# Attention output path reworked to handle two head quads per PSUM accumulation, with start-up DMA and warm-up reordering

A Trainium2 kernel in raw Bass, reviewed for correctness before it was run.

## The reference

~~~python
import numpy as np
import jax
import jax.numpy as jnp
def _softmax(x, axis=-1):
    return jax.nn.softmax(x, axis=axis)
def _gelu(x):
    return jax.nn.gelu(x, approximate=True)
def _silu(x):
    return jax.nn.silu(x)
def _sigmoid(x):
    return jax.nn.sigmoid(x)
def _layernorm(x, axis=-1, eps=1e-05):
    m = jnp.mean(x, axis=axis, keepdims=True)
    v = jnp.var(x, axis=axis, keepdims=True)
    return (x - m) / jnp.sqrt(v + eps)
def _scatter_add(tgt, idx, src, axis=0):
    return tgt.at[idx].add(src)
def _segment_sum(src, seg, n):
    return jax.ops.segment_sum(src, seg, n)
kernel_name = 'mk_adaln_d1_jaxref_r8_6120d9'
def setup_inputs(seed: int=0):
    np.random.seed(seed)
    _w = jnp.asarray
    def _L0_attn_setup():
        import jax, jax.numpy as jnp
        import numpy as np
        import math
        D_MODEL = 128
        N_HEADS = 16
        D_K = D_MODEL // N_HEADS
        MAX_REL = 128
        def _rel_bias_matrix(rel_bias, seq_len):
            pos = jnp.arange(seq_len)
            rel = pos[:, None] - pos[None, :]
            idx = jnp.clip(rel, -MAX_REL, MAX_REL) + MAX_REL
            return rel_bias[:, idx]
        key = jax.random.key(seed)
        ks = jax.random.split(key, 10)
        B, S = (2, 256)
        std = 1.0 / math.sqrt(D_MODEL)
        inp = {'x': jax.random.normal(ks[0], (B, S, D_MODEL), dtype=jnp.float32), 'Wq': jax.random.normal(ks[1], (D_MODEL, D_MODEL), dtype=jnp.float32) * std, 'bq': jnp.zeros((D_MODEL,), dtype=jnp.float32), 'Wk': jax.random.normal(ks[2], (D_MODEL, D_MODEL), dtype=jnp.float32) * std, 'bk': jnp.zeros((D_MODEL,), dtype=jnp.float32), 'Wv': jax.random.normal(ks[3], (D_MODEL, D_MODEL), dtype=jnp.float32) * std, 'bv': jnp.zeros((D_MODEL,), dtype=jnp.float32), 'Wo': jax.random.normal(ks[4], (D_MODEL, D_MODEL), dtype=jnp.float32) * std, 'bo': jnp.zeros((D_MODEL,), dtype=jnp.float32), 'rel_bias': jax.random.normal(ks[5], (N_HEADS, 2 * MAX_REL + 1), dtype=jnp.float32) * 0.02}
        return inp
    _L0_attn_in = _L0_attn_setup()
    def _L0_ffn_setup():
        import jax, jax.numpy as jnp
        import numpy as np
        B, S, D, H, E = (4, 256, 128, 512, 8)
        EPS = 1e-12
        def _wn(v, g):
            n = jnp.sqrt(jnp.sum(v * v, axis=-1, keepdims=True))
            return v / jnp.maximum(n, EPS) * g[:, None]
        key = jax.random.key(seed)
        ks = jax.random.split(key, 8)
        return {'x': jax.random.normal(ks[0], (B, S, D), dtype=jnp.float32), 'gate_v': jax.random.normal(ks[1], (E, D), dtype=jnp.float32), 'gate_g': jnp.ones((E,), dtype=jnp.float32), 'gate_b': jnp.zeros((E,), dtype=jnp.float32), 'w1_v': jax.random.normal(ks[2], (E, H, D), dtype=jnp.float32), 'w1_g': jnp.ones((E, H), dtype=jnp.float32), 'b1': jnp.zeros((E, H), dtype=jnp.float32), 'w2_v': jax.random.normal(ks[3], (E, D, H), dtype=jnp.float32), 'w2_g': jnp.ones((E, D), dtype=jnp.float32), 'b2': jnp.zeros((E, D), dtype=jnp.float32)}
    _L0_ffn_in = _L0_ffn_setup()
    _L0_c = _w((lambda *s: np.random.randn(*s).astype(np.float32) * 0.05)(8, 128))
    _L0_wmod = _w((lambda *s: np.random.randn(*s).astype(np.float32) * 0.05)(128, 6 * 128) * 128 ** (-0.5))
    _d = {'L0_attn_x': _L0_attn_in['x'], 'L0_attn_Wq': _L0_attn_in['Wq'], 'L0_attn_bq': _L0_attn_in['bq'], 'L0_attn_Wk': _L0_attn_in['Wk'], 'L0_attn_bk': _L0_attn_in['bk'], 'L0_attn_Wv': _L0_attn_in['Wv'], 'L0_attn_bv': _L0_attn_in['bv'], 'L0_attn_Wo': _L0_attn_in['Wo'], 'L0_attn_bo': _L0_attn_in['bo'], 'L0_attn_rel_bias': _L0_attn_in['rel_bias'], 'L0_ffn_gate_v': _L0_ffn_in['gate_v'], 'L0_ffn_gate_g': _L0_ffn_in['gate_g'], 'L0_ffn_gate_b': _L0_ffn_in['gate_b'], 'L0_ffn_w1_v': _L0_ffn_in['w1_v'], 'L0_ffn_w1_g': _L0_ffn_in['w1_g'], 'L0_ffn_b1': _L0_ffn_in['b1'], 'L0_ffn_w2_v': _L0_ffn_in['w2_v'], 'L0_ffn_w2_g': _L0_ffn_in['w2_g'], 'L0_ffn_b2': _L0_ffn_in['b2'], 'L0_c': _L0_c, 'L0_wmod': _L0_wmod}
    _x0 = _d['L0_attn_x']
    _d['L0_attn_x'] = jax.random.normal(jax.random.fold_in(jax.random.key(seed), 1), (8, 256, 128), dtype=_x0.dtype)
    del _x0
    return _d
def reference(L0_attn_x, L0_attn_Wq, L0_attn_bq, L0_attn_Wk, L0_attn_bk, L0_attn_Wv, L0_attn_bv, L0_attn_Wo, L0_attn_bo, L0_attn_rel_bias, L0_ffn_gate_v, L0_ffn_gate_g, L0_ffn_gate_b, L0_ffn_w1_v, L0_ffn_w1_g, L0_ffn_b1, L0_ffn_w2_v, L0_ffn_w2_g, L0_ffn_b2, L0_c, L0_wmod):
    def _L0_attn_ref(x, Wq, bq, Wk, bk, Wv, bv, Wo, bo, rel_bias):
        import jax, jax.numpy as jnp
        import numpy as np
        import math
        D_MODEL = 128
        N_HEADS = 16
        D_K = D_MODEL // N_HEADS
        MAX_REL = 128
        def _rel_bias_matrix(rel_bias, seq_len):
            pos = jnp.arange(seq_len)
            rel = pos[:, None] - pos[None, :]
            idx = jnp.clip(rel, -MAX_REL, MAX_REL) + MAX_REL
            return rel_bias[:, idx]
        B, S, _ = x.shape
        def proj(W, b):
            y = x @ W.T + b
            return y.reshape(B, S, N_HEADS, D_K).transpose(0, 2, 1, 3)
        Q, K, V = (proj(Wq, bq), proj(Wk, bk), proj(Wv, bv))
        scores = jnp.einsum('bhqd,bhkd->bhqk', Q, K) / math.sqrt(D_K)
        scores = scores + _rel_bias_matrix(rel_bias, S)[None]
        attn = jax.nn.softmax(scores, axis=-1)
        out = jnp.einsum('bhqk,bhkd->bhqd', attn, V)
        out = out.transpose(0, 2, 1, 3).reshape(B, S, D_MODEL)
        return out @ Wo.T + bo
    def _L0_ffn_ref(x, gate_v, gate_g, gate_b, w1_v, w1_g, b1, w2_v, w2_g, b2):
        import jax, jax.numpy as jnp
        import numpy as np
        B, S, D, H, E = (4, 256, 128, 512, 8)
        EPS = 1e-12
        def _wn(v, g):
            n = jnp.sqrt(jnp.sum(v * v, axis=-1, keepdims=True))
            return v / jnp.maximum(n, EPS) * g[:, None]
        b, s, d = x.shape
        xf = x.reshape(-1, d)
        gw = _wn(gate_v, gate_g)
        gates = jax.nn.softmax(xf @ gw.T + gate_b, axis=-1)
        top_k = min(2, E)
        _, top_idx = jax.lax.top_k(gates, top_k)
        out = jnp.zeros_like(xf)
        for i in range(E):
            mask = jnp.any(top_idx == i, axis=1).astype(xf.dtype)[:, None]
            xm = xf * mask
            W1 = _wn(w1_v[i], w1_g[i])
            h = xm @ W1.T + b1[i]
            h = h * jax.nn.sigmoid(h)
            W2 = _wn(w2_v[i], w2_g[i])
            out = out + mask * (h @ W2.T + b2[i])
        return out.reshape(b, s, d)
    x = L0_attn_x
    mod = (_silu(L0_c) @ L0_wmod).reshape(L0_c.shape[0], 6, 1, -1)
    sa, ca, ga, sb, cb, gb = (mod[:, 0], mod[:, 1], mod[:, 2], mod[:, 3], mod[:, 4], mod[:, 5])
    ga = (2 * (ga >= 0) - 1) * jnp.maximum(jnp.abs(ga), 0.25)
    gb = (2 * (gb >= 0) - 1) * jnp.maximum(jnp.abs(gb), 0.25)
    h = _layernorm(x, axis=-1) * (1 + ca) + sa
    x = x + ga * _L0_attn_ref(h, L0_attn_Wq, L0_attn_bq, L0_attn_Wk, L0_attn_bk, L0_attn_Wv, L0_attn_bv, L0_attn_Wo, L0_attn_bo, L0_attn_rel_bias)
    h = _layernorm(x, axis=-1) * (1 + cb) + sb
    x = x + gb * _L0_ffn_ref(h, L0_ffn_gate_v, L0_ffn_gate_g, L0_ffn_gate_b, L0_ffn_w1_v, L0_ffn_w1_g, L0_ffn_b1, L0_ffn_w2_v, L0_ffn_w2_g, L0_ffn_b2)
    return x
_drawn_inputs = setup_inputs
def setup_inputs(seed=0):
    import zlib
    import numpy as np
    out = dict(_drawn_inputs(seed))
    spreads = {'L0_attn_bq': (0.0, 0.463),
     'L0_attn_bk': (0.0, 2.0),
     'L0_attn_bv': (0.0, 0.1),
     'L0_attn_bo': (0.0, 0.1),
     'L0_ffn_gate_g': (1.0, 0.2),
     'L0_ffn_gate_b': (0.0, 0.1),
     'L0_ffn_w1_g': (1.0, 0.2),
     'L0_ffn_b1': (0.0, 0.365),
     'L0_ffn_w2_g': (1.0, 0.2),
     'L0_ffn_b2': (0.0, 0.1)}
    factors = {'L0_attn_rel_bias': 27.344}
    for name, (base, spread) in spreads.items():
        noise = np.random.default_rng([zlib.crc32(name.encode()), seed]).standard_normal(out[name].shape)
        drawn = base * np.exp(spread * noise) if base else spread * noise
        out[name] = jnp.asarray(drawn.astype(out[name].dtype))
    for name, factor in factors.items():
        out[name] = (out[name] * factor).astype(out[name].dtype)
    return out
~~~

## The kernel before

This version passed the check below.

Parts that the change does not touch are left out, as marked.

~~~python
from contextlib import ExitStack
import concourse.bass as bass
from concourse import mybir
F32 = mybir.dt.float32
F32R = mybir.dt.float32r
U32 = mybir.dt.uint32
ALU = mybir.AluOpType
ACT = mybir.ActivationFunctionType
AX = mybir.AxisListType
P = 128
LN_EPS = 1e-5
NORM_EPS = 1e-12
GATE_FLOOR = 0.25
LOG_SMALLEST = -104.0
def at_least(engine, semaphore, count):
    if not isinstance(count, int) or count > 0:
        engine.wait_ge(semaphore, count)
def counted(engine, count):
    if not isinstance(count, int):
        engine.compute_val(count)
    return count
def column_places(B, E, HC):
# ... lines 23 to 26 left out
        at += n
    return places, at
def adaln_block_kernel(nc, x, w_in_out, columns, rel_ext, gate_v, gate_g, gate_b, w1_v, w1_in_hid, w2_v,
                       w2_hid_out, wmod, out):
    B, S, D = x.shape
    H = rel_ext.shape[0]
    DK = D // H
    E, HID, _ = w1_v.shape
    QT = S // P
    TILES = B * QT
    HT = 4
    QUADS = H // HT
    REP = P // (HT * DK)
    HC = HID // P
    GROUP = 512
    GT = GROUP // P
    GB = GROUP // S
    GROUPS = B * S // GROUP
    BW = S + P
    SCORE_SCALE = float(DK) ** -0.5
    assert D == P and S == 2 * P and HT * DK * REP == P and B == E and E == 8
    places, COLS = column_places(B, E, HC)
    C_C, C_BQ, C_BK, C_BV, C_BO = (places[name] for name in ("c", "bq", "bk", "bv", "bo"))
    C_B1, C_W1G, C_W2G, C_B2 = (places[name] for name in ("b1", "w1_g", "w2_g", "b2"))
    with ExitStack() as ctx:
        def sb(name, shape, dt=F32):
            return ctx.enter_context(nc.sbuf_tensor(name, shape, dt))
        def sem(name):
            return ctx.enter_context(nc.semaphore(name))
        bank = [ctx.enter_context(nc.psum_tensor(f"bank{i}", [P, 512], F32)) for i in range(8)]
        score_bank, turned_bank = bank[0:2], bank[2:4]
        pv_bank, ot_bank, front_bank, tail_bank = bank[4:8]
        stack_bank = (front_bank, tail_bank)
        ident = sb("ident", [P, P])
# ... lines 61 to 70 left out
        band = sb("band", [P, H, BW])
        x_sb = sb("x_sb", [P, TILES, D])
        stats = sb("stats", [P, QT, 6])
        mean_var = sb("mean_var", [P, QT, 2])
        rstd = sb("rstd", [P, QT])
        minus_half = sb("minus_half", [P, GT])
        half = sb("half", [P, 8])
        normed = sb("normed", [P, QT, D])
        h_t = sb("h_t", [P, S])
        qk = sb("qk", [P, 2, S])
        qk_hi = sb("qk_hi", [P, 2, S], F32R)
        qk_lo = sb("qk_lo", [P, 2, S], F32R)
        stack = sb("stack", [P, QUADS, 2, S], F32R)
        v_wide = sb("v_wide", [P, QT, H, 32])
        ZR = 4
        z = sb("z", [P, ZR, QT, S])
        z_max = sb("z_max", [P, ZR, QT])
        w = sb("w", [P, ZR, QT, S])
        PR = 8
        probs = sb("probs", [P, PR, QT, S])
        o_sb = sb("o_sb", [P, S])
        recip = sb("recip", [P, QT, HT])
        attn = sb("attn", [P, QT, D])
        attn_t = sb("attn_t", [P, S])
        gated_t = sb("gated_t", [P, S])
        w1_raw = sb("w1_raw", [P, HC, D])
        w2_raw = sb("w2_raw", [P, HID])
        squares = sb("squares", [P, HID])
        norm_sq = sb("norm_sq", [P, 8])
        norm = sb("norm", [P, 8])
        norm_scale = sb("norm_scale", [P, 2, 8])
        w1_t = sb("w1_t", [P, HID])
        w2_t = sb("w2_t", [P, HC, D])
        w_scale = sb("w_scale", [P, E, HC + 1])
# ... lines 105 to 107 left out
        w2_lo = sb("w2_lo", [P, E, HC, D], F32R)
        gate_rows = sb("gate_rows", [E, D])
        gate_g_col = sb("gate_g_col", [E, 1])
        gate_b_row = sb("gate_b_row", [P, E])
        gate_sq = sb("gate_sq", [E, D])
        gate_norm = sb("gate_norm", [E, 4])
# ... lines 114 to 126 left out
        mask_rows = nc.dram_tensor("mask_rows", [E, GROUP], F32, kind="Internal").ap()
# ... lines 128 to 130 left out
        HR = 4
# ... lines 132 to 244 left out
        CLOSING = 3
        def batches(engine, head_step):
            for h in range(H):
                head_step(0, h, True, False, True)
            with engine.Fori(1, B - 1) as b:
                for h in range(H):
                    head_step(b, h, True, True, True)
            for h in range(H):
                head_step(B - 1, h, True, True, False)
            for h in range(CLOSING):
                head_step(B, h, False, True, False)
        N1 = E * HC
        HALF_E = E // 2
        LAG = 3
        def parts(whole):
            n = GROUP if whole else GROUP // 2
            return [(i, slice(i * n, (i + 1) * n)) for i in range(GROUP // n)]
        def groups(engine, step):
            step(0, True, False, True)
            with engine.Fori(1, GROUPS - 1) as g:
                step(g, True, True, True)
            step(GROUPS - 1, True, True, False)
            step(GROUPS, False, True, False)
        @block.sync
        def _(sp):
            sp.dma_start(cols[:, :], columns).then_inc(s_cols, 16)
            sp.dma_start(x_sb[:, 0:QT, :], x_dram[:, 0:QT, :]).then_inc(s_x[0], 16)
            sp.dma_start(wmod_sb[:, :], wmod).then_inc(s_wmod, 16)
            sp.dma_start(w_t[:, :, :], w_in_out).then_inc(s_w, 16)
            sp.dma_start(x_sb[:, QT:TILES, :], x_dram[:, QT:TILES, :]).then_inc(s_x[1], 16)
            def load_band(g):
                sp.dma_start(band[:, HT * g:HT * (g + 1), :], band_dram(g)).then_inc(s_band[g], 16)
            def load_expert(e):
                sp.dma_start(w1_raw[:, :, :], w1_dram[:, bass.ds(e * HC, HC), :]).then_inc(s_exp_w, 16)
                sp.dma_start(w2_raw[:, :], w2_dram[:, bass.ds(e, 1), :]).then_inc(s_exp_w, 16)
            def load_expert_t(e):
                sp.dma_start(w1_t[:, :].unsqueeze(1), w1_t_dram[:, bass.ds(e, 1), :]).then_inc(s_exp_t, 16)
                sp.dma_start(w2_t[:, :, :], w2_t_dram[:, bass.ds(e * HC, HC), :]).then_inc(s_exp_t, 16)
            load_band(0)
            load_expert(0)
            for g in range(1, QUADS):
                load_band(g)
            load_expert_t(0)
            with sp.Fori(1, E) as e:
                sp.wait_ge(s_sq, (HC + 1) * e)
                load_expert(e)
                sp.wait_ge(s_w1l, e)
                sp.wait_ge(s_w2l, e)
                load_expert_t(e)
            def spread_masks(g):
                first = isinstance(g, int) and g == 0
                ready, read, stored = counted(sp, g + 1), counted(sp, 16 * g), counted(sp, 16 * (g + 1))
                used = [counted(sp, E * (g - 1) + HALF_E * (i + 1)) for i in range(2)]
                sp.wait_ge(s_mask, ready)
                for i in range(2):
                    at_least(sp, s_wide[i], read)
                sp.dma_start(mask_rows, mask_t[:, :]).then_inc(s_mask_out, 16)
                sp.wait_ge(s_mask_out, stored)
                for i in range(2):
                    if first:
                        sp.wait_ge(s_pv, QUADS * B - 1 + i)
                    else:
                        sp.wait_ge(s_masked, used[i])
                    sp.dma_start(mask_wide[:, HALF_E * i:HALF_E * (i + 1), :], bass.AP(
                        mask_rows.tensor, HALF_E * i * GROUP, [[0, P], [GROUP, HALF_E], [1, GROUP]])).then_inc(s_wide[i], 16)
            spread_masks(0)
            with sp.Fori(1, GROUPS) as g:
                spread_masks(g)
                sp.wait_ge(s_final, g)
                sp.dma_start(out_dram[:, bass.ds((g - 1) * GT, GT), :],
                             x_sb[:, bass.ds((g - 1) * GT, GT), :]).then_inc(s_out, 16)
            for i in range(2):
                sp.wait_ge(s_final, GROUPS + i)
                at = slice((GROUPS - 1) * GT + i * QT, (GROUPS - 1) * GT + (i + 1) * QT)
                sp.dma_start(out_dram[:, at, :], x_sb[:, at, :]).then_inc(s_out, 16)
            sp.wait_ge(s_out, 16 * (GROUPS + 1))
        @block.gpsimd
        def _(pool):
# ... lines 323 to 325 left out
            pool.wait_ge(s_ident0, 1)
            pool.affine_select(out=ident[:, :], in_=ident[:, :], compare_op=ALU.not_equal, fill=1.0, base=0,
                               pattern=[[-1, P]], channel_multiplier=1).then_inc(s_ident, 1)
            pool.wait_ge(s_consts, 2)
            def row_rstd(b):
                pool.wait_ge(s_eps, b + 1)
                pool.tensor_tensor(rstd[:, :], mean_var[:, :, 1], minus_half[:, 0:QT], ALU.pow).then_inc(s_rstd, 1)
            pool.memset(sel[:, :, :, :, :, :].bitcast(F32), 0.0).then_inc(s_selz, 1)
            pool.wait_ge(s_selz, 1)
            pool.wait_ge(s_ident, 1)
            ones = ident[:, :].rearrange("p (g j d) -> p g j d", g=QUADS, j=HT)
            for k, reps in enumerate(((0, 1), (2, 3), (0, 2), (1, 3))):
                if k == 2:
                    row_rstd(0)
                for r in reps:
                    pool.tensor_copy(sel[:, k, :, :, r, :], ones).then_inc(s_sel, 1)
            pool.memset(v_wide[:, :, :, :], 0.0).then_inc(s_vz, 1)
            pool.wait_ge(s_vz, 1)
            pool.memset(v_wide[:, :, :, DK:DK + 1], 1.0).then_inc(s_vinit, 1)
            pool.iota(expert_no[:, :, :], pattern=[[0, GT], [1, E]], base=0, channel_multiplier=0,
                      allow_small_or_imprecise_dtypes=True).then_inc(s_no, 1)
            def front(g):
                pool.wait_ge(s_eps2, 2 * g + 2)
                pool.tensor_tensor(rstd2[:, :], mean_var2[:, :, 1], minus_half[:, 0:GT], ALU.pow).then_inc(s_rstd2, 1)
            def head_step(b, h, own, prev, nxt):
                if not own:
                    return
                n = b * H + h
                ready, turned = counted(pool, n + 1), counted(pool, n - ZR + 1)
                pool.wait_ge(s_consts, 2)
                pool.wait_ge(s_z, ready)
                at_least(pool, s_t, turned)
                for qt in range(QT):
                    sub = pool.tensor_scalar(w[:, h % ZR, qt, :], z[:, h % ZR, qt, :], -1.0,
                                             z_max[:, h % ZR, qt:qt + 1], ALU.mult, ALU.add)
                sub.then_inc(s_w_sub, 1)
                if nxt and h == 1:
# ... lines 363 to 394 left out
        def _(dve):
# ... lines 396 to 399 left out
            def row_mean_var(b):
                seen, used = counted(dve, b + 1), counted(dve, b)
                dve.wait_ge(s_x[0], 16)
                dve.wait_ge(s_stats, seen)
                at_least(dve, s_norm, used)
# ... lines 405 to 416 left out
            def make_h_t(b):
                dve.wait_ge(s_hT_ps, b + 1)
                at_least(dve, s_v_ps, b)
                dve.tensor_scalar(h_t[:, :], front_bank[:, 0:S], mod[:, 1, bass.ds(b, 1)],
                                  mod[:, 0, bass.ds(b, 1)], ALU.mult, ALU.add).then_inc(s_hT, 1)
            def split_hi(b):
                dve.wait_ge(s_qk, 2 * (b + 1))
                at_least(dve, s_rep_ps, QUADS * b)
                dve.tensor_copy(qk_hi[:, :, :], qk[:, :, :]).then_inc(s_hi, 1)
            def split_lo(b):
                dve.wait_ge(s_hi, b + 1)
                dve.tensor_tensor(qk_lo[:, :, :], qk[:, :, :], qk_hi[:, :, :].bitcast(F32),
                                  ALU.subtract).then_inc(s_lo, 1)
            dve.wait_ge(s_x[0], 16)
            row_stats(0)
            row_mean_var(0)
            dve.wait_ge(s_cols, 16)
            dve.tensor_scalar(bq_scaled[:, :], cols[:, C_BQ:C_BQ + 1], SCORE_SCALE, None, ALU.mult).then_inc(s_bq, 1)
            dve.wait_ge(s_cexp, 1)
            dve.tensor_scalar(silu_c[:, 1, :], silu_c[:, 0, :], 1.0, None, ALU.add).then_inc(s_sc, 1)
            dve.wait_ge(s_sc, 1)
            dve.reciprocal(silu_c[:, 2, :], silu_c[:, 1, :]).then_inc(s_sc, 1)
            dve.wait_ge(s_sc, 2)
            dve.tensor_tensor(silu_c[:, 0, :], silu_c[:, 2, :], cols[:, C_C:C_C + B], ALU.mult).then_inc(s_sc, 1)
            make_normed(0)
            dve.wait_ge(s_mod_ps, 1)
# ... lines 443 to 450 left out
            for i, j in enumerate((2, 5)):
                g = mod[:, j, :]
                dve.tensor_scalar(gate_tmp[:, i, 0, :], g, 0.0, 2.0, ALU.is_ge, ALU.mult).then_inc(s_mod, 1)
                dve.scalar_tensor_tensor(out=gate_tmp[:, i, 1, :], in0=g, scalar=-1.0, in1=g, op0=ALU.mult,
                                         op1=ALU.max).then_inc(s_mod, 1)
# ... lines 456 to 460 left out
            for i, o in enumerate((ga_col[:, 0, :], gb_col[:, :])):
                dve.scalar_tensor_tensor(out=o, in0=gate_tmp[:, i, 0, :], scalar=-1.0, in1=gate_tmp[:, i, 1, :],
                                         op0=ALU.add, op1=ALU.mult).then_inc(s_mod, 1)
            split_hi(0)
            dve.wait_ge(s_mod, 11)
            dve.tensor_scalar(ga_col[:, 1, :], ga_col[:, 0, :], cols[:, C_BO:C_BO + 1], None,
                              ALU.mult).then_inc(s_mod, 1)
            split_lo(0)
            def front_stats(g):
# ... lines 470 to 500 left out
            def front_gates(g, part):
                wide = [P, GT, E]
                if part == 0:
                    dve.wait_ge(s_logit_ps, g + 1)
                    dve.tensor_tensor(logits[:, 0, :, :], front_bank[:, 0:GT * E].rearrange("p (t e) -> p t e", t=GT),
                                      gate_b_row[:, :].unsqueeze(1).to_broadcast(wide), ALU.add).then_inc(s_logit, 1)
                    dve.wait_ge(s_logit, 4 * g + 1)
                    dve.tensor_reduce(top[:, :], logits[:, 0, :, :], AX.X, ALU.max).then_inc(s_logit, 1)
                    dve.wait_ge(s_logit, 4 * g + 2)
                    dve.tensor_tensor(logits[:, 1, :, :], logits[:, 0, :, :],
                                      top[:, :].unsqueeze(2).to_broadcast(wide), ALU.subtract).then_inc(s_logit, 1)
                    dve.wait_ge(s_logit, 4 * g + 3)
                    dve.tensor_scalar(logits[:, 2, :, :], logits[:, 1, :, :], LOG_SMALLEST, None,
# ... lines 514 to 529 left out
                if part == 2:
                    dve.wait_ge(s_top, 3 * g + 3)
                    at_least(dve, s_mask_ps, g)
                    for k in range(2):
                        last = dve.tensor_tensor(chosen[:, k, :, :], expert_no[:, :, :],
                                                 top_no[:, :, k].unsqueeze(2).to_broadcast(wide), ALU.is_equal)
                    last.then_inc(s_chosen, 1)
                    dve.wait_ge(s_chosen, 2 * g + 1)
                    dve.tensor_tensor(chosen[:, 2, :, :], chosen[:, 0, :, :], chosen[:, 1, :, :],
                                      ALU.add).then_inc(s_chosen, 1)
            def head_step(b, h, own, prev, nxt):
                n = b * H + h
                if own:
                    scored, subtracted = counted(dve, n + 1), counted(dve, n - ZR + 1)
                    dve.wait_ge(s_band[h // HT], 16)
                    dve.wait_ge(s_score, scored)
                    at_least(dve, s_w_sub, subtracted)
                    for qt in range(QT):
                        last_key = qt * P
                        last = dve.tensor_tensor_reduce(
                            z[:, h % ZR, qt, :], score_bank[h % 2][:, qt * S:(qt + 1) * S],
                            band[:, h, last_key:last_key + S][:, ::-1], 1.0, -3.0e38, ALU.add, ALU.max,
                            z_max[:, h % ZR, qt:qt + 1])
                    last.then_inc(s_z, 1)
                if (prev and h in (2, 6)) or (own and h in (10, 14)):
                    quad = b * QUADS + (h - 2) // 4 - 2
                    g = ((h - 2) // 4 + 2) % QUADS
                    turned = ot_bank[:, 0:S].rearrange("p (t j c) -> p t j c", t=QT, j=HT)
                    dve.wait_ge(s_oT, quad + 1)
                    dve.reciprocal(recip[:, :, :], turned[:, :, :, DK]).then_inc(s_rc, 1)
                    dve.wait_ge(s_rc, quad + 1)
                    if h == 10:
                        at_least(dve, s_aT_ps, b)
                    dst = attn[:, :, :].rearrange("p t (g j d) -> p t g j d", g=QUADS, j=HT)
                    dve.tensor_tensor(dst[:, :, g, :, :], turned[:, :, :, 0:DK],
                                      recip[:, :, :].unsqueeze(3).to_broadcast([P, QT, HT, DK]),
                                      ALU.mult).then_inc(s_at, 1)
                if nxt and h == 0:
                    if not prev:
                        dve.wait_ge(s_x[1], 16)
                    row_stats(b + 1)
                if nxt and h == 1:
                    row_mean_var(b + 1)
                if not prev and h == 2:
                    dve.wait_ge(s_gate_in, 48)
                    dve.tensor_tensor_reduce(gate_sq[:, :], gate_rows[:, :], gate_rows[:, :], 1.0, 0.0, ALU.mult, ALU.add,
                                             gate_norm[:, 0:1]).then_inc(s_gsq, 1)
                if not prev and h == 6:
                    dve.wait_ge(s_gnorm, 1)
                    dve.tensor_scalar(gate_norm[:, 2:3], gate_norm[:, 1:2], NORM_EPS, None, ALU.max).then_inc(s_gsq, 1)
                    dve.wait_ge(s_gsq, 2)
                    dve.reciprocal(gate_norm[:, 3:4], gate_norm[:, 2:3]).then_inc(s_gsq, 1)
                    dve.wait_ge(s_gsq, 3)
                    dve.tensor_scalar(gate_scaled[:, :], gate_rows[:, :], gate_norm[:, 3:4], gate_g_col[:, 0:1],
                                      ALU.mult, ALU.mult).then_inc(s_gsq, 1)
                if nxt and h == 3:
                    make_normed(b + 1)
                if own and h == 4:
                    dve.wait_ge(s_v_ps, b + 1)
                    at_least(dve, s_pv, QUADS * b)
                    if isinstance(b, int) and b == 0:
                        dve.wait_ge(s_vinit, 1)
                    dve.tensor_copy(v_wide[:, :, :, 0:DK], front_bank[:, 0:QT * D].rearrange(
                        "p (t h d) -> p t h d", t=QT, h=H)).then_inc(s_v, 1)
                if nxt and h == 7:
                    make_h_t(b + 1)
                if own and h == 11:
                    dve.wait_ge(s_nrm, b + 1)
                    dve.tensor_scalar(norm_scale[:, 0, 0:HC + 1], norm[:, 0:HC + 1], NORM_EPS, None,
                                      ALU.max).then_inc(s_ns, 1)
                    dve.wait_ge(s_ns, 3 * b + 1)
                    dve.reciprocal(norm_scale[:, 1, 0:HC + 1], norm_scale[:, 0, 0:HC + 1]).then_inc(s_ns, 1)
                if own and h == 13:
                    dve.wait_ge(s_ns, 3 * b + 2)
                    e = bass.ds(b, 1)
                    dve.tensor_tensor(w_scale[:, e, 0:HC], norm_scale[:, 1, 0:HC].unsqueeze(1),
                                      cols[:, bass.ds(C_W1G + b * HC, HC)].unsqueeze(1), ALU.mult)
                    dve.tensor_tensor(w_scale[:, e, HC:HC + 1], norm_scale[:, 1, HC:HC + 1].unsqueeze(1),
                                      cols[:, bass.ds(C_W2G + b, 1)].unsqueeze(1), ALU.mult).then_inc(s_ns, 1)
                if own and h == 9:
                    e = bass.ds(b, 1)
# ... lines 611 to 627 left out
                if own and not nxt:
# ... lines 629 to 635 left out
                    if h == 7:
                        dve.wait_ge(s_gate_ps, 1)
                        dve.tensor_copy(gate_t[:, :], front_bank[:, 0:E]).then_inc(s_gate, 1)
                    if h == 10:
                        dve.wait_ge(s_sq, B * (HC + 1))
# ... lines 641 to 654 left out
            def expert_step(g, own, prev, nxt):
                for t in range(N1):
# ... lines 657 to 662 left out
                    if (own and t % HC == 1 and t > HC + 1) or (prev and t in (1, HC + 1)):
                        e = (t // HC - 2) % E
                        no = E * g + t // HC - 2
                        dve.wait_ge(s_wide[e // HALF_E], 16 * (g + 1 if t > HC + 1 else g))
                        if e == 0:
                            at_least(dve, s_gated2, g)
# ... lines 669 to 673 left out
                        for i, part in parts(own or e < E - 1):
                            dve.wait_ge(s_yout, no + 1 + i)
                            dve.tensor_tensor(dst[:, part], y_out[:, e % 2, part], mask_wide[:, e, part],
                                              ALU.mult).then_inc(s_masked, 1)
                    if prev and t == 12:
                        for i, part in parts(own):
# ... lines 680 to 689 left out
                        front_normed(g + 1)
                    if nxt and t == 18:
                        front_h2(g + 1)
                    if nxt and t == 22:
                        front_lo(g + 1)
                    if nxt and t in (24, 26, 27):
                        front_gates(g + 1, (t - 23) // 2)
                    if own and t % 2 == 0:
                        split_hidden_lo(g, t)
            groups(dve, expert_step)
        @block.scalar
        def _(act):
            act.dma_start(gate_rows[:, :], gate_v).then_inc(s_gate_in, 16)
            act.dma_start(gate_g_col[:, :], gate_g.rearrange("(e a) -> e a", a=1)).then_inc(s_gate_in, 16)
            act.dma_start(gate_b_row[:, :], bass.AP(gate_b.tensor, 0, [[0, P], [1, E]])).then_inc(s_gate_in, 16)
            act.wait_ge(s_cols, 16)
            act.activation(silu_c[:, 0, :], cols[:, C_C:C_C + B], ACT.Exp, scale=-1.0).then_inc(s_cexp, 1)
            def evacuate_qk(b):
                act.wait_ge(s_qk_ps, b + 1)
                at_least(act, s_lo, b)
                act.activation(qk[:, 0, :], front_bank[:, 0:S], ACT.Identity, bias=bq_scaled[:, 0:1],
                               scale=SCORE_SCALE).then_inc(s_qk, 1)
                act.activation(qk[:, 1, :], front_bank[:, S:2 * S], ACT.Identity,
                               bias=cols[:, C_BK:C_BK + 1]).then_inc(s_qk, 1)
            def evacuate_stack(b, g):
                act.wait_ge(s_rep_ps, QUADS * b + g + 1)
                at_least(act, s_score, H * (b - 1) + HT * (g + 1))
                act.activation(stack[:, g, :, :], stack_bank[g % 2][:, :].rearrange("p (i s) -> p i s", i=2),
                               ACT.Copy).then_inc(s_rep, 1)
# ... lines 719 to 721 left out
            def front_mask(g):
                act.wait_ge(s_mask_ps, g + 1)
                at_least(act, s_mask_out, 16 * g)
                act.activation(mask_t[:, :], front_bank[0:E, :], ACT.Copy).then_inc(s_mask, 1)
            def front_hi(g):
                act.wait_ge(s_h2, g + 1)
                act.activation(x_hi[:, bass.ds(g, 1), :], h2_t[:, :].unsqueeze(1), ACT.Copy).then_inc(s_xhi, 1)
            def head_step(b, h, own, prev, nxt):
                if own and h < QUADS - 1:
                    evacuate_stack(b, h + 1)
                if (own and h >= 3) or (prev and h < 3):
                    n = b * H + h - 3
                    slot = (h - 3) % PR
                    act.wait_ge(s_t, n + 1)
                    if slot % HT == 0:
                        at_least(act, s_pv, b * QUADS + (h - 3) // HT - 1)
                    act.activation(probs[:, slot, :, :],
                                   turned_bank[(h - 3) % 2][:, :].rearrange("p (k q) -> p k q", k=QT),
                                   ACT.Exp, scale=-1.0).then_inc(s_p, 1)
                if (prev and h == 3) or (own and h in (7, 11, 15)):
                    quad = b * QUADS + (h - 7) // 4
                    act.wait_ge(s_pv, quad + 1)
                    at_least(act, s_oT, quad)
                    act.activation(o_sb[:, :], pv_bank[:, 0:S], ACT.Copy).then_inc(s_o, 1)
                if own and h in (5, 6):
                    if h == 5:
                        act.wait_ge(s_exp_w, 32 * (b + 1))
                        at_least(act, s_nrm, b)
                    for k in ((0, 1), (2, 3))[h - 5]:
                        act.activation(squares[:, k * D:(k + 1) * D], w1_raw[:, k, :],
                                       ACT.Square, accum_out=norm_sq[:, k:k + 1]).then_inc(s_sq, 1)
                if own and h == 8:
                    act.wait_ge(s_sq, (HC + 1) * b + HC)
                    act.activation(squares[:, :], w2_raw[:, :], ACT.Square,
                                   accum_out=norm_sq[:, HC:HC + 1]).then_inc(s_sq, 1)
                if own and h == 7:
                    act.wait_ge(s_exp_t, 32 * (b + 1))
                    act.activation(w1_hi[:, bass.ds(b, 1), :], w1_t[:, :].unsqueeze(1), ACT.Copy).then_inc(s_w1h, 1)
                if own and h == 12:
                    act.activation(w2_hi[:, bass.ds(b, 1), :, :], w2_t[:, :, :].unsqueeze(1),
                                   ACT.Copy).then_inc(s_w2h, 1)
                if prev and h == 8:
# ... lines 764 to 784 left out
            def expert_step(g, own, prev, nxt):
                for t in range(N1):
# ... lines 787 to 809 left out
                    if prev and t == 8:
                        for i in range(GB):
                            act.wait_ge(s_sum, (E - 1) * g + (0 if own else i))
                            last = act.activation(gated2[:, i * S:(i + 1) * S], summed[:, i * S:(i + 1) * S],
                                                  ACT.Copy, scale=gb_col[:, bass.ds((g - 1) * GB + i, 1)])
# ... lines 815 to 822 left out
        def _(pe):
            def turn(dst, src, n=P):
                return pe.transpose(dst, src, ident[0:n, 0:n])
            def turn_normed(b):
# ... lines 827 to 836 left out
            def make_stack(b, g):
                pe.wait_ge(s_lo, b + 1)
                at_least(pe, s_rep, QUADS * b + g - 1)
                if g == 1:
                    at_least(pe, s_x2, b - 1)
                for i in range(2):
                    for part, lo in ((qk_hi, 0), (qk_lo, 1)):
                        choose = sel[:, 2 * i + lo, g, :, :, :].rearrange("p j r d -> p (j r d)")
                        last = pe.matmul(stack_bank[g % 2][:, i * S:(i + 1) * S], choose, part[:, i, :],
                                         start=(lo == 0), stop=(lo == 1))
                last.then_inc(s_rep_ps, 1)
            pe.wait_ge(s_ident, 1)
            def stay_warm(turns, times):
                for _ in range(turns):
                    last = turn(bank[1][:, 0:P], ident[:, :])
                last.then_inc(s_warm, 1)
                pe.wait_ge(s_warm, times)
            stay_warm(24, 1)
            turn_normed(0)
            pe.wait_ge(s_wmod, 16)
            pe.wait_ge(s_sc, 3)
            for j in range(6):
                half_bank, at = (bank[2], j) if j < 2 else (bank[3], j - 2)
                last = pe.matmul(half_bank[:, at * B:(at + 1) * B], wmod_sb[:, j * D:(j + 1) * D], silu_c[:, 0, :],
                                 start=True, stop=True)
                if j in (1, 5):
                    last.then_inc(s_mod_ps, 1)
            pe.wait_ge(s_w, 16)
            project_qk(0)
            stay_warm(16, 2)
            pe.wait_ge(s_sel, 8)
            for g in range(2):
# ... lines 869 to 887 left out
            def head_step(b, h, own, prev, nxt):
                n = b * H + h
                if own:
                    g, j = h // HT, h % HT
                    if j == 0:
                        pe.wait_ge(s_rep, QUADS * b + g + 1)
                    at_least(pe, s_z, n - 1)
                    for qt in range(QT):
                        part = stack[32 * j:32 * (j + 1), g, :, :]
                        last = pe.matmul(score_bank[h % 2][:, qt * S:(qt + 1) * S],
                                         part[:, 0, qt * P:(qt + 1) * P], part[:, 1, :], start=True, stop=True)
                    last.then_inc(s_score, 1)
                if (own and h >= 3) or (prev and h < 3):
                    m = b * H + h - 3
                    slot = (h - 3) % ZR
                    pe.wait_ge(s_w_sub, m + 1)
                    at_least(pe, s_p, m - 1)
                    for qt in range(QT):
                        for kt in range(QT):
                            at = kt * S + qt * P
                            last = turn(turned_bank[(h - 3) % 2][:, at:at + P],
                                        w[:, slot, qt, kt * P:(kt + 1) * P])
                    last.then_inc(s_t, 1)
                if (prev and h == 3) or (own and h in (7, 11, 15)):
                    quad = b * QUADS + (h - 7) // 4
                    g = ((h - 7) // 4) % QUADS
                    pe.wait_ge(s_p, HT * (quad + 1))
                    at_least(pe, s_o, quad)
                    if h == 7:
                        pe.wait_ge(s_v, b + 1)
                    for kt in range(QT):
                        for j in range(HT):
                            last = pe.matmul(pv_bank[32 * j:32 * (j + 1), 0:S], v_wide[:, kt, HT * g + j, :],
                                             probs[:, (HT * g + j) % PR, kt, :], start=(kt == 0),
                                             stop=(kt == QT - 1), skip_group_check=True)
                    last.then_inc(s_pv, 1)
                if (prev and h in (1, 5)) or (own and h in (9, 13)):
                    quad = b * QUADS + (h - 1) // 4 - 2
                    pe.wait_ge(s_o, quad + 1)
                    at_least(pe, s_at, quad)
                    for qt in range(QT):
                        last = turn(ot_bank[:, qt * P:(qt + 1) * P], o_sb[:, qt * P:(qt + 1) * P])
                    last.then_inc(s_oT, 1)
                if own and h < 2:
                    make_stack(b, h + 2)
                if own and h == 3:
                    pe.wait_ge(s_rep, QUADS * (b + 1))
                    for qt in range(QT):
                        last = pe.matmul(front_bank[:, qt * D:(qt + 1) * D], h_t[:, qt * P:(qt + 1) * P],
                                         w_t[:, 2, :], start=True, stop=True)
                    last.then_inc(s_v_ps, 1)
                if nxt and h == 6:
                    turn_normed(b + 1)
                if prev and h == 8:
                    pe.wait_ge(s_at, QUADS * b)
                    for qt in range(QT):
                        last = turn(tail_bank[:, qt * P:(qt + 1) * P], attn[:, qt, :])
                    last.then_inc(s_aT_ps, 1)
                if prev and h == 10:
                    pe.wait_ge(s_aT, b)
                    pe.matmul(tail_bank[:, S:2 * S], w_t[:, 3, :], attn_t[:, :], start=True,
                              stop=True).then_inc(s_y, 1)
                if prev and h == 12:
                    pe.wait_ge(s_yg, b)
                    for qt in range(QT):
                        last = turn(tail_bank[:, qt * P:(qt + 1) * P], gated_t[:, qt * P:(qt + 1) * P])
                    last.then_inc(s_yb, 1)
# ... lines 955 to 958 left out
                if own and not nxt:
                    if h == 6:
                        pe.wait_ge(s_gsq, 4)
                        pe.wait_ge(s_v, B)
                        turn(front_bank[:, 0:E], gate_scaled[:, :], E).then_inc(s_gate_ps, 1)
                    if h == 9:
                        pe.wait_ge(s_gate, 1)
# ... lines 966 to 1015 left out
_ATTENTION = ('L0_attn_Wq', 'L0_attn_Wk', 'L0_attn_Wv', 'L0_attn_Wo')
_COLUMNS = {"c": 'L0_c', "bq": 'L0_attn_bq', "bk": 'L0_attn_bk', "bv": 'L0_attn_bv', "bo": 'L0_attn_bo',
            "b1": 'L0_ffn_b1', "w1_g": 'L0_ffn_w1_g', "w2_g": 'L0_ffn_w2_g', "b2": 'L0_ffn_b2'}
def kernel(**inputs):
# ... lines 1020 to 1024 left out
    D = inputs['L0_attn_x'].shape[2]
    rel = inputs['L0_attn_rel_bias']
    S = inputs['L0_attn_x'].shape[1]
    reach = (rel.shape[1] - 1) // 2
    at = _np.clip(_np.arange(2 * S) - (S - 1), -reach, reach) + reach
    E, HID = inputs['L0_ffn_b1'].shape
# ... lines 1031 to 1043 left out
    for name, a in ins.items():
        a = _np.ascontiguousarray(a)
        arrays[f"in_{name}_dram"] = a
        args.append(nc.dram_tensor(f"in_{name}_dram", a.shape, _mybir.dt.from_np(a.dtype), kind="ExternalInput").ap())
    out = nc.dram_tensor("out_0_dram", inputs['L0_attn_x'].shape, _mybir.dt.float32, kind="ExternalOutput").ap()
# ... lines 1049 to 1052 left out
~~~

## The change

The change halves the evacuate and transpose work after the probability-times-value matmuls. Even and odd quads of heads get different columns of the 32-wide value blocks (0–7 with their sum in 16, and 8–15 with their sum in 17). Both quads then accumulate into one PSUM result, and a single copy, transpose pair and reciprocal serves eight heads. It also moves the gate loads to the sync queue, loads `x` first, computes the first `rstd` earlier and shortens the PE warm-up.

~~~diff
--- before.py
+++ after.py
@@ -35,8 +35,10 @@
     QT = S // P
     TILES = B * QT
     HT = 4
     QUADS = H // HT
+    PAIRS = QUADS // 2
+    C_SUM = 2 * DK
     REP = P // (HT * DK)
     HC = HID // P
     GROUP = 512
     GT = GROUP // P
@@ -81,16 +83,17 @@
         qk_hi = sb("qk_hi", [P, 2, S], F32R)
         qk_lo = sb("qk_lo", [P, 2, S], F32R)
         stack = sb("stack", [P, QUADS, 2, S], F32R)
         v_wide = sb("v_wide", [P, QT, H, 32])
+        v_pairs = v_wide[:, :, :, :].rearrange("p t (m u j) c -> p (t m) u j c", m=PAIRS, u=2)
         ZR = 4
         z = sb("z", [P, ZR, QT, S])
         z_max = sb("z_max", [P, ZR, QT])
         w = sb("w", [P, ZR, QT, S])
         PR = 8
         probs = sb("probs", [P, PR, QT, S])
         o_sb = sb("o_sb", [P, S])
-        recip = sb("recip", [P, QT, HT])
+        recip = sb("recip", [P, QT, HT, 2])
         attn = sb("attn", [P, QT, D])
         attn_t = sb("attn_t", [P, S])
         gated_t = sb("gated_t", [P, S])
         w1_raw = sb("w1_raw", [P, HC, D])
@@ -266,10 +269,10 @@
             step(GROUPS - 1, True, True, False)
             step(GROUPS, False, True, False)
         @block.sync
         def _(sp):
+            sp.dma_start(x_sb[:, 0:QT, :], x_dram[:, 0:QT, :]).then_inc(s_x[0], 16)
             sp.dma_start(cols[:, :], columns).then_inc(s_cols, 16)
-            sp.dma_start(x_sb[:, 0:QT, :], x_dram[:, 0:QT, :]).then_inc(s_x[0], 16)
             sp.dma_start(wmod_sb[:, :], wmod).then_inc(s_wmod, 16)
             sp.dma_start(w_t[:, :, :], w_in_out).then_inc(s_w, 16)
             sp.dma_start(x_sb[:, QT:TILES, :], x_dram[:, QT:TILES, :]).then_inc(s_x[1], 16)
             def load_band(g):
@@ -281,8 +284,11 @@
                 sp.dma_start(w1_t[:, :].unsqueeze(1), w1_t_dram[:, bass.ds(e, 1), :]).then_inc(s_exp_t, 16)
                 sp.dma_start(w2_t[:, :, :], w2_t_dram[:, bass.ds(e * HC, HC), :]).then_inc(s_exp_t, 16)
             load_band(0)
             load_expert(0)
+            sp.dma_start(gate_rows[:, :], gate_v).then_inc(s_gate_in, 16)
+            sp.dma_start(gate_g_col[:, :], gate_g.rearrange("(e a) -> e a", a=1)).then_inc(s_gate_in, 16)
+            sp.dma_start(gate_b_row[:, :], bass.AP(gate_b.tensor, 0, [[0, P], [1, E]])).then_inc(s_gate_in, 16)
             for g in range(1, QUADS):
                 load_band(g)
             load_expert_t(0)
             with sp.Fori(1, E) as e:
@@ -334,15 +340,16 @@
             pool.wait_ge(s_selz, 1)
             pool.wait_ge(s_ident, 1)
             ones = ident[:, :].rearrange("p (g j d) -> p g j d", g=QUADS, j=HT)
             for k, reps in enumerate(((0, 1), (2, 3), (0, 2), (1, 3))):
-                if k == 2:
+                if k == 1:
                     row_rstd(0)
                 for r in reps:
                     pool.tensor_copy(sel[:, k, :, :, r, :], ones).then_inc(s_sel, 1)
             pool.memset(v_wide[:, :, :, :], 0.0).then_inc(s_vz, 1)
             pool.wait_ge(s_vz, 1)
-            pool.memset(v_wide[:, :, :, DK:DK + 1], 1.0).then_inc(s_vinit, 1)
+            for u in range(2):
+                pool.memset(v_pairs[:, :, u, :, C_SUM + u:C_SUM + u + 1], 1.0).then_inc(s_vinit, 1)
             pool.iota(expert_no[:, :, :], pattern=[[0, GT], [1, E]], base=0, channel_multiplier=0,
                       allow_small_or_imprecise_dtypes=True).then_inc(s_no, 1)
             def front(g):
                 pool.wait_ge(s_eps2, 2 * g + 2)
@@ -550,21 +557,23 @@
                             z[:, h % ZR, qt, :], score_bank[h % 2][:, qt * S:(qt + 1) * S],
                             band[:, h, last_key:last_key + S][:, ::-1], 1.0, -3.0e38, ALU.add, ALU.max,
                             z_max[:, h % ZR, qt:qt + 1])
                     last.then_inc(s_z, 1)
-                if (prev and h in (2, 6)) or (own and h in (10, 14)):
-                    quad = b * QUADS + (h - 2) // 4 - 2
-                    g = ((h - 2) // 4 + 2) % QUADS
+                if (prev and h == 6) or (own and h == 14):
+                    pair = b * PAIRS + (h - 6) // 8 - 1
+                    m = PAIRS - 1 if h == 6 else 0
                     turned = ot_bank[:, 0:S].rearrange("p (t j c) -> p t j c", t=QT, j=HT)
-                    dve.wait_ge(s_oT, quad + 1)
-                    dve.reciprocal(recip[:, :, :], turned[:, :, :, DK]).then_inc(s_rc, 1)
-                    dve.wait_ge(s_rc, quad + 1)
-                    if h == 10:
+                    dve.wait_ge(s_oT, pair + 1)
+                    dve.reciprocal(recip[:, :, :, :], turned[:, :, :, C_SUM:C_SUM + 2]).then_inc(s_rc, 1)
+                    dve.wait_ge(s_rc, pair + 1)
+                    if h == 14:
                         at_least(dve, s_aT_ps, b)
-                    dst = attn[:, :, :].rearrange("p t (g j d) -> p t g j d", g=QUADS, j=HT)
-                    dve.tensor_tensor(dst[:, :, g, :, :], turned[:, :, :, 0:DK],
-                                      recip[:, :, :].unsqueeze(3).to_broadcast([P, QT, HT, DK]),
-                                      ALU.mult).then_inc(s_at, 1)
+                    dst = attn[:, :, :].rearrange("p t (m u j d) -> p t m u j d", m=PAIRS, u=2, j=HT)
+                    for u in range(2):
+                        last = dve.tensor_tensor(dst[:, :, m, u, :, :], turned[:, :, :, u * DK:(u + 1) * DK],
+                                                 recip[:, :, :, u].unsqueeze(3).to_broadcast([P, QT, HT, DK]),
+                                                 ALU.mult)
+                    last.then_inc(s_at, 1)
                 if nxt and h == 0:
                     if not prev:
                         dve.wait_ge(s_x[1], 16)
                     row_stats(b + 1)
@@ -587,11 +596,13 @@
                 if own and h == 4:
                     dve.wait_ge(s_v_ps, b + 1)
                     at_least(dve, s_pv, QUADS * b)
                     if isinstance(b, int) and b == 0:
-                        dve.wait_ge(s_vinit, 1)
-                    dve.tensor_copy(v_wide[:, :, :, 0:DK], front_bank[:, 0:QT * D].rearrange(
-                        "p (t h d) -> p t h d", t=QT, h=H)).then_inc(s_v, 1)
+                        dve.wait_ge(s_vinit, 2)
+                    values = front_bank[:, 0:QT * D].rearrange("p (t u j d) -> p t u j d", t=QT * PAIRS, u=2, j=HT)
+                    for u in range(2):
+                        last = dve.tensor_copy(v_pairs[:, :, u, :, u * DK:(u + 1) * DK], values[:, :, u, :, :])
+                    last.then_inc(s_v, 1)
                 if nxt and h == 7:
                     make_h_t(b + 1)
                 if own and h == 11:
                     dve.wait_ge(s_nrm, b + 1)
@@ -698,11 +709,8 @@
                         split_hidden_lo(g, t)
             groups(dve, expert_step)
         @block.scalar
         def _(act):
-            act.dma_start(gate_rows[:, :], gate_v).then_inc(s_gate_in, 16)
-            act.dma_start(gate_g_col[:, :], gate_g.rearrange("(e a) -> e a", a=1)).then_inc(s_gate_in, 16)
-            act.dma_start(gate_b_row[:, :], bass.AP(gate_b.tensor, 0, [[0, P], [1, E]])).then_inc(s_gate_in, 16)
             act.wait_ge(s_cols, 16)
             act.activation(silu_c[:, 0, :], cols[:, C_C:C_C + B], ACT.Exp, scale=-1.0).then_inc(s_cexp, 1)
             def evacuate_qk(b):
                 act.wait_ge(s_qk_ps, b + 1)
@@ -737,12 +745,12 @@
                         at_least(act, s_pv, b * QUADS + (h - 3) // HT - 1)
                     act.activation(probs[:, slot, :, :],
                                    turned_bank[(h - 3) % 2][:, :].rearrange("p (k q) -> p k q", k=QT),
                                    ACT.Exp, scale=-1.0).then_inc(s_p, 1)
-                if (prev and h == 3) or (own and h in (7, 11, 15)):
-                    quad = b * QUADS + (h - 7) // 4
-                    act.wait_ge(s_pv, quad + 1)
-                    at_least(act, s_oT, quad)
+                if (prev and h == 3) or (own and h == 11):
+                    pair = b * PAIRS + (h - 3) // 8 - 1
+                    act.wait_ge(s_pv, 2 * (pair + 1))
+                    at_least(act, s_oT, pair)
                     act.activation(o_sb[:, :], pv_bank[:, 0:S], ACT.Copy).then_inc(s_o, 1)
                 if own and h in (5, 6):
                     if h == 5:
                         act.wait_ge(s_exp_w, 32 * (b + 1))
@@ -850,9 +858,9 @@
                 for _ in range(turns):
                     last = turn(bank[1][:, 0:P], ident[:, :])
                 last.then_inc(s_warm, 1)
                 pe.wait_ge(s_warm, times)
-            stay_warm(24, 1)
+            stay_warm(20, 1)
             turn_normed(0)
             pe.wait_ge(s_wmod, 16)
             pe.wait_ge(s_sc, 3)
             for j in range(6):
@@ -911,21 +919,23 @@
                 if (prev and h == 3) or (own and h in (7, 11, 15)):
                     quad = b * QUADS + (h - 7) // 4
                     g = ((h - 7) // 4) % QUADS
                     pe.wait_ge(s_p, HT * (quad + 1))
-                    at_least(pe, s_o, quad)
+                    if g % 2 == 0:
+                        at_least(pe, s_o, b * PAIRS + g // 2)
                     if h == 7:
                         pe.wait_ge(s_v, b + 1)
                     for kt in range(QT):
                         for j in range(HT):
                             last = pe.matmul(pv_bank[32 * j:32 * (j + 1), 0:S], v_wide[:, kt, HT * g + j, :],
-                                             probs[:, (HT * g + j) % PR, kt, :], start=(kt == 0),
-                                             stop=(kt == QT - 1), skip_group_check=True)
+                                             probs[:, (HT * g + j) % PR, kt, :],
+                                             start=(g % 2 == 0 and kt == 0),
+                                             stop=(g % 2 == 1 and kt == QT - 1), skip_group_check=True)
                     last.then_inc(s_pv, 1)
-                if (prev and h in (1, 5)) or (own and h in (9, 13)):
-                    quad = b * QUADS + (h - 1) // 4 - 2
-                    pe.wait_ge(s_o, quad + 1)
-                    at_least(pe, s_at, quad)
+                if (prev and h == 5) or (own and h == 13):
+                    pair = b * PAIRS + (h - 5) // 8 - 1
+                    pe.wait_ge(s_o, pair + 1)
+                    at_least(pe, s_at, pair)
                     for qt in range(QT):
                         last = turn(ot_bank[:, qt * P:(qt + 1) * P], o_sb[:, qt * P:(qt + 1) * P])
                     last.then_inc(s_oT, 1)
                 if own and h < 2:
@@ -938,9 +948,9 @@
                     last.then_inc(s_v_ps, 1)
                 if nxt and h == 6:
                     turn_normed(b + 1)
                 if prev and h == 8:
-                    pe.wait_ge(s_at, QUADS * b)
+                    pe.wait_ge(s_at, PAIRS * b)
                     for qt in range(QT):
                         last = turn(tail_bank[:, qt * P:(qt + 1) * P], attn[:, qt, :])
                     last.then_inc(s_aT_ps, 1)
                 if prev and h == 10:
~~~

## The check

The check is the build for the chip, then a run in the instruction-level simulator with its race detector on. The run must end, and the outputs must be finite and agree with the reference within bounds. The ways it can end:

A. it passes
B. a data race: two accesses to the same memory (SBUF, PSUM or DRAM) that nothing orders, a PSUM bank conflict among them
C. a semaphore race: a wait that different increments can meet, or an increment or clear that is not ordered with a wait and can change what the wait sees
D. deadlock or hang: instructions wait on each other for ever, whether the build finds the cycle, the simulator stops, or the run times out
E. NaN or inf turns up in an output or on the way
F. wrong values: finite, but they differ from the reference by more than the check allows
G. a read of memory that was never written or still holds another tile's data, or an access out of bounds
H. the build refuses the kernel: no space, an operand or instruction that the hardware rules do not allow, or a check of the builder such as low-precision accumulation
I. the chip stops the program with an error

## The review, before the run

**PSUM accumulation in `pv_bank`.** The riskiest change is `start=(g % 2 == 0 and kt == 0)`: one group now spans two head steps.
- Each head `j` writes its own quadrant, `pv_bank[32 * j:32 * (j + 1), 0:S]`. The Trainium skill's PSUM page clears written-bits per bank and quadrant, so the four starts do not disturb each other.
- The visible attention code writes nothing else to this bank between quads.
- Quad order is h=7 (g=0), 11 (g=1), 15 (g=2) and the next step's h=3 (g=3), so the pairs are (0,1) and (2,3).

**Zeros and sums.**
- The pool clears `v_wide`, waits on `s_vz`, then sets column 16 for u=0 and column 17 for u=1.
- DVE writes only columns `u * DK:(u + 1) * DK`, so the other quad's columns stay zero and contribute exact zeros.
- `s_vinit` gets two increments and DVE waits for 2. PE is behind `s_v`.

**`s_pv`, `s_o`.**
- `s_pv` still counts quads. ACT at h=11 has pair 2b and waits for 4b+2. At h=3 it has pair 2b-1 and waits for 4b.
- PE restarts the bank at h=7 after `s_o` ≥ 2b (ACT's h=3) and at h=15 after `s_o` ≥ 2b+1 (ACT's h=11). Odd quads need no wait, as the bank has not been read yet.
- The probability-slot and `v_wide` reuse waits on `s_pv` keep their meaning.

**`o_sb`, `s_oT`, `s_at`, `s_rc`.**
- PE turns pair 2b-1 at h=5 and 2b at h=13, after `s_o` pair+1 and `s_at` pair.
- ACT overwrites `o_sb` only after `s_oT` ≥ pair.
- DVE handles pair 2b-1 at h=6 (m=1) and 2b at h=14 (m=0). Its wait for `s_oT` ≥ pair+1 implies `s_at` ≥ pair, so `recip` and `ot_bank` are free.
- PE's h=8 wait is `PAIRS * b`, matched by DVE's h=6.
- `attn` is first overwritten at h=14, behind `s_aT_ps` ≥ b. Over eight batches these counters reach 16.

**Deadlock.**
- PE's h=11 PV needs `s_p` ≥ 16b+8, which ACT reaches at h=10, before its h=11 evacuation.
- ACT's h=3 exp needs PE's h=3 turn, which precedes the PV in PE's code.
- PE at h=13 needs ACT h=11, and DVE at h=14 needs PE h=13. No cycle appears.
- Dropped waits lose no ordering for PE: at h=11 and prev h=3 the `s_p` wait names a later ACT instruction than the old `s_o` wait did.

**Layout.**
- In `v_pairs`, t has stride 512 and m has stride 256 with count 2, so `(t m)` merges.
- `values` index qt·128+m·64+u·32+j·8+d matches the head order, and so does `dst`.
- `recip[:, :, :, u]` matches column `C_SUM + u`. All operands have at most three free dimensions, as before.

**Paired DVE writes with one increment.** The value copies and normalising multiplies signal on the second instruction only. The `z` and `w_scale` code already relied on that in-order idiom.

**Start-up.**
- Three gate DMAs still add 48 to `s_gate_in`, which DVE awaits in full. They wait on nothing on the sync queue.
- `x` and `cols` have separate semaphores.
- `row_rstd(0)` at k=1 depends on `s_eps` from DVE's first statistics, which precede any use of `sel`.
- The shorter warm-up keeps its one increment.

**Numerics and space.** Probabilities are finite, so adding zero products is harmless. The sums stay in fp32 and are positive. `recip` grows by 32 bytes per partition.

**Least trusted place.** This is the hand-over after `CLOSING = 3`. The last batch's h=3, 5, 6 and 8 actions are called from code not shown. The bank must stay untouched from step B-1's h=15 until quad 31 at closing h=3, and no hidden wait may still expect 32 on `s_o`, `s_oT` or `s_at`. The new h values are a subset of the old ones. The old quad-31 PV wrote the same bank at that point. That makes a fault there unlikely.

Chances: A 0.82, B 0.04, C 0.01, D 0.05, E 0.01, F 0.03, G 0.01, H 0.02, I 0.01

Forecast: A

## The result

The version passed the check.

## Which parts matter

Each of these was run through the same check:

- the change without its part at lines 92 to 285 (from `recip = sb("recip", [P, QT, HT])`) of the kernel before: was refused by the build ("IndexError: too many indices for AP: access pattern is 3-dimensional, but 4 were indexed /   line 398, in adaln_block_kernel: @block.vector /   line 654, in _: batches(dve, head_step)")
- the change without its part at lines 554 to 704 (from `if (prev and h in (2, 6)) or (own and h in (10, 14)):`) of the kernel before: was refused by the build ("AssertionError: reciprocal free size mismatch: AP[0] has 16 elements per partition, AP[1] has 8 elements per partition /   line 401, in adaln_block_kernel: @block.vector /   line 653, in _: batches(dve, head_step)")
- the change without its part at lines 915 to 942 (from `at_least(pe, s_o, quad)`) of the kernel before: deadlocked ("DeadlockException: Deadlock detected! / simulate(): machine quiescent with 21 timeline(s) still parked — deadlock: /   core 0 I-1990: parked on SemWait { wait: SyncWait { sync_type: semaphore, id: 130, ant_name: Some("qk_in_psum"), wait_mode: sem_ge_imm, wait_value: Some(2), wait_reg: None }, receive_overhead_ns: 4 }")

## Why

The run passed, so the question is what keeps each merged step in order.

**Two quads in one accumulation.** `pv_bank` is opened once per pair, by `start=(g % 2 == 0 and kt == 0)`. Each `j` has its own 32-partition quadrant, so the four opening matmuls do not clear each other.

PE restarts the bank only at h=7 (g=0) and h=15 (g=2), behind `at_least(pe, s_o, b * PAIRS + g // 2)`. That is `s_o` ≥ 2b and ≥ 2b+1, which ACT's copies at h=3 and h=11 supply. ACT reads after `act.wait_ge(s_pv, 2 * (pair + 1))`, so both quads are in.

Had `start` stayed `kt == 0`, the odd quad's first matmuls, which write all 32 rows of each quadrant, would have replaced the even quad's values and sums with zeros, and the reciprocal would have been taken of a zero sum (not run).

**Columns.** Even quads hold values in columns 0–7 and the sum in 16. Odd quads use 8–15 and 17. The rest of `v_wide` is zero from the pool's memset, so each quad adds zero to the other's columns. With `C_SUM = DK` instead, column 8 would have held an even quad's sum plus an odd quad's value (not run).

**Counters.** `s_pv` still counts quads, while `s_o`, `s_oT`, `s_rc` and `s_at` count pairs. Every printed waiter on those four had to change unit.

The third run with a part left out shows this for PE. It restores PE's old lines, down to `pe.wait_ge(s_at, QUADS * b)`. In trip b=0, PE reaches the old turn at h=9 first, with quad 0, and waits for `s_o` ≥ 1. The old wait before the h=11 matmuls asks for the same value, and lies later in PE's code.

The changed ACT no longer copies at h=7. Its first increment of `s_o` is at h=11, behind `s_pv` ≥ 2. The second increment of `s_pv` comes from PE's matmuls at h=11, which PE cannot reach from h=9. PE and ACT therefore wait on each other.

The tool printed a wait on `qk_in_psum` for 2. That value fits `act.wait_ge(s_qk_ps, b + 1)` for batch 1, whose product PE can no longer deliver. The name's declaration and the call site are left out, so this link is an inference.

In the new code the first pair's turn sits at h=13. PE's h=11 matmuls come before it, and the copy at ACT's h=11 lies between the two.

**`attn`.** DVE finishes pair 2b-1 at h=6, making `s_at` 2b, and PE reads at h=8 behind `pe.wait_ge(s_at, PAIRS * b)`. DVE overwrites from h=14, after `at_least(dve, s_aT_ps, b)`. The guard moved from h=10 to h=14, because no normalise step runs at h=10 now. Left under `h == 10` it would never have executed (not run).

**Shapes.** The other two runs show that `recip` and the reciprocal that writes it must change together. The old 3-D tile fails on four indices. The old reciprocal meets 16 elements against 8. Both stop at the build and say nothing about ordering or values.

**Not settled.** The `start` and `stop` flags, the column layout, the ACT part, the DMA order, the earlier `row_rstd(0)` and the shorter warm-up were never isolated. The first left-out part also spans the DMA lines on the sync queue, and the second the gate loads on ACT, but the build stopped before they could matter. `batches` closes with only h=0, 1 and 2 for step B, so the last pair's steps at h=3, 5, 6 and 8 are issued from lines left out. Only the passing run vouches for them.

## On a chip

The `start` flags are set by hand, with `skip_group_check=True`, and the Trainium skill's page "PSUM — Partial Sum Buffer" says that a mistake there gives wrong numbers without an error. The simulator pass supports the flags, but no chip run is shown, and nothing shown measures the effect of the shorter warm-up or of the new DMA order.

## The review in hindsight

The forecast was right. The step that decided it was counting `s_pv` in quads and `s_o`, `s_oT` and `s_at` in pairs at each h. In particular it placed ACT's first copy at h=11 after PE's h=11 matmuls, and PE's turn at h=13 after that copy. The deadlocked run, which puts the turn back at h=9 among other old lines, fits the view that the change depends on this order.

The check that the dropped waits at h=11 and h=3 lose nothing also holds. The old `s_o` wait at h=11 named ACT's copy at h=7, and `s_p` ≥ 16b+8 names ACT's h=10.

The least trusted place, the hand-over after `CLOSING = 3`, was a fair choice, since those calls are left out. One small gap: the deadlock paragraph checks the new code for a cycle. It does not say that the old turn at h=9 and the old `s_o` wait before the h=11 matmuls would each have closed one.

## What to carry to other kernels

When two steps are merged into one, list every semaphore whose unit changes and rewrite every wait on it on every engine; a consumer left on the old unit can wait for an increment that its own later code must enable, as the restored PE lines did. Keep apart the counters that still count the old unit, and work out the first trip with numbers. For matmuls sharing one PSUM accumulation, check that only the first one in each bank and quadrant sets `start`, and, where their results are meant to stay separate, that each contributor has zeros in the others' columns.
